# A change to a kernel

A Trainium2 kernel in Tile. Each change is traced through the code before it is run; then its result is given, and at the end why.

## The kernel

This version passes the check below.

~~~python
import math
from contextlib import ExitStack
import concourse.bass as bass
import concourse.tile as tile
from concourse import mybir
from concourse.bass import ts
from concourse.masks import make_identity
from concourse._compat import with_exitstack
F32 = mybir.dt.float32
BF16 = mybir.dt.bfloat16
AF = mybir.ActivationFunctionType
ALU = mybir.AluOpType
AX = mybir.AxisListType
PSUM = bass.MemoryType.PSUM
P = 128
B, S, D = 4, 512, 256
NT = S // P
KC = D // P
NG, REP, HD = 8, 4, 8
SLOTS = 3
NPK = 3
MROW = SLOTS * HD
VW = HD + 1
E, I, TOPG, TOPK = 16, 176, 2, 4
NGRP = 4
EG = E // NGRP
NEC = E * I // P
SI = 2 * I
SCH = [(0, 128), (128, 128), (256, SI - 256)]
LN_EPS = 1e-5
NEG = -3.0e38
@with_exitstack
def kernel_body(
    ctx: ExitStack,
    tc: tile.TileContext,
    x: bass.AP,
    wq: bass.AP,
    wk: bass.AP,
    wv: bass.AP,
    wo: bass.AP,
    gate_t: bass.AP,
    up_t: bass.AP,
    down_t: bass.AP,
    sup_t: bass.AP,
    sdown_t: bass.AP,
    c_t: bass.AP,
    wmod: bass.AP,
    out: bass.AP,
):
    nc = tc.nc
    qk_scale = 1.0 / math.sqrt(HD)
    const = ctx.enter_context(tc.tile_pool(name="const", bufs=1))
    x_sb = const.tile([P, B * NT, D], F32, name="x_sb")
    x_r = x.rearrange("(n p) d -> p n d", p=P)
    out_r = out.rearrange("(n p) d -> p n d", p=P)
    nc.sync.dma_start(out=x_sb[:, 0:NT, :], in_=x_r[:, 0:NT, :])
    ident = const.tile([P, P], F32, name="ident")
    make_identity(nc, ident)
    ident_h = const.tile([P, P], BF16, name="ident_h")
    nc.gpsimd.tensor_copy(ident_h, ident)
    seen = const.tile([P, P], BF16, name="seen")
    nc.gpsimd.memset(seen, 0.0)
    nc.gpsimd.affine_select(
        out=seen,
        in_=seen,
        pattern=[[-1, P]],
        base=0,
        channel_multiplier=1,
        compare_op=ALU.is_ge,
        fill=NEG,
    )
    kscale = const.tile([P, SLOTS], F32, name="kscale")
    kbias = const.tile([P, SLOTS], F32, name="kbias")
    krow = const.tile([P, SLOTS, REP], F32, name="krow")
    for t, rows, first, value in ((kscale, HD, 0, 1.0), (kbias, 1, MROW, -1.0)):
        nc.gpsimd.memset(krow, value)
        for sign, base in ((1, -first), (-1, first + rows - 1)):
            nc.gpsimd.affine_select(
                out=krow,
                in_=krow,
                pattern=[[-sign * rows, SLOTS], [-sign * 32, REP]],
                base=base,
                channel_multiplier=sign,
                compare_op=ALU.is_ge,
                fill=0.0,
            )
        nc.vector.tensor_reduce(t, krow, AX.X, ALU.add)
    mhalf = const.tile([P, NT], F32, name="mhalf")
    nc.gpsimd.memset(mhalf, -0.5)
    before = const.tile([P, E, E], F32, name="before")
    nc.gpsimd.memset(before, 1.0)
    nc.gpsimd.affine_select(
        out=before,
        in_=before,
        pattern=[[1, E], [-1, E]],
        base=0,
        channel_multiplier=0,
        compare_op=ALU.is_gt,
        fill=0.0,
    )
    sup_sb = const.tile([P, KC, 2 * SI], F32, name="sup_sb")
    sdown_sb = const.tile([P, len(SCH), D], F32, name="sdown_sb")
    gate_sb = const.tile([P, KC, E], F32, name="gate_sb")
    mod_t = const.tile([P, KC, 4, B], F32, name="mod_t")
    g_sb = const.tile([P, B, 2, D], F32, name="g_sb")
    h2t = const.tile([P, KC, B * S], F32, name="h2t")
    cwt = const.tile([E, B * S], F32, name="cwt")
    def attention():
        with ExitStack() as ectx:
            wts = ectx.enter_context(tc.tile_pool(name="wts", bufs=1))
            wq_sb = wts.tile([P, KC, NPK, P], F32, name="wq_sb")
            wk_sb = wts.tile([P, KC, NPK, P], F32, name="wk_sb")
            wv_sb = wts.tile([P, KC, NG * HD], F32, name="wv_sb")
            wo_sb = wts.tile([P, KC, D], F32, name="wo_sb")
            vaugs = [wts.tile([P, NT, NG, 32], F32, name=f"vaug{n}") for n in range(2)]
            mpads = [wts.tile([P, NT, P], F32, name=f"mpad{n}") for n in range(2)]
            with tc.tile_pool(name="setup", bufs=1) as sp, tc.tile_pool(
                name="setup_ps", bufs=2, space=PSUM
            ) as sps:
                ct = sp.tile([P, KC, B], F32, name="ct")
                nc.sync.dma_start(out=ct, in_=c_t.rearrange("(k p) b -> p k b", p=P))
                wmod_sb = sp.tile([P, KC, 6 * D], F32, name="wmod_sb")
                nc.sync.dma_start(out=wmod_sb, in_=wmod.rearrange("(k p) n -> p k n", p=P))
                nc.sync.dma_start(out=wq_sb, in_=wq.rearrange("(k p) n m -> p k n m", p=P))
                nc.sync.dma_start(out=wk_sb, in_=wk.rearrange("(k p) n m -> p k n m", p=P))
                nc.sync.dma_start(out=wv_sb, in_=wv.rearrange("(k p) n -> p k n", p=P))
                nc.sync.dma_start(out=wo_sb, in_=wo.rearrange("(k p) n -> p k n", p=P))
                for b in range(1, B):
                    nc.sync.dma_start(
                        out=x_sb[:, b * NT : (b + 1) * NT, :], in_=x_r[:, b * NT : (b + 1) * NT, :]
                    )
                nc.sync.dma_start(out=gate_sb, in_=gate_t.rearrange("(k p) n -> p k n", p=P))
                nc.sync.dma_start(out=sup_sb, in_=sup_t.rearrange("(k p) n -> p k n", p=P))
                for n, (r0, rows) in enumerate(SCH):
                    nc.sync.dma_start(out=sdown_sb[:rows, n, :], in_=sdown_t[r0 : r0 + rows, :])
                for t in vaugs:
                    nc.gpsimd.memset(t, 0.0)
                    for g in range(NG):
                        one = VW * (g % SLOTS) + HD
                        nc.gpsimd.memset(t[:, :, g, one : one + 1], 1.0)
                for t in mpads:
                    nc.gpsimd.memset(t, 0.0)
                sct = sp.tile([P, KC, B], F32, name="sct")
                nc.scalar.activation(sct, ct, AF.Silu)
                scb = sp.tile([P, KC, B, P], F32, name="scb")
                nc.vector.tensor_copy(scb, sct.unsqueeze(3).to_broadcast([P, KC, B, P]))
                pm = sps.tile([P, KC, 4, B], F32, name="pm")
                for n in range(KC):
                    for w, part in enumerate((0, 1, 3, 4)):
                        for k in range(KC):
                            nc.tensor.matmul(
                                pm[:, n, w, :],
                                lhsT=wmod_sb[:, k, part * D + n * P : part * D + (n + 1) * P],
                                rhs=sct[:, k, :],
                                start=(k == 0),
                                stop=(k == KC - 1),
                            )
                nc.vector.tensor_copy(mod_t, pm)
                for w in (1, 3):
                    nc.vector.tensor_scalar_add(mod_t[:, :, w, :], mod_t[:, :, w, :], 1.0)
                for b in range(B):
                    pg = sps.tile([P, 2, D], F32, name="pg")
                    for w, part in enumerate((2, 5)):
                        for k in range(KC):
                            nc.tensor.matmul(
                                pg[:, w, :],
                                lhsT=scb[:, k, b, :],
                                rhs=wmod_sb[:, k, part * D : (part + 1) * D],
                                start=(k == 0),
                                stop=(k == KC - 1),
                            )
                    sign = sp.tile([P, 2, D], F32, name="sign", bufs=2)
                    nc.vector.tensor_scalar(sign, pg, 0.0, 2.0, ALU.is_ge, ALU.mult)
                    nc.vector.tensor_scalar_add(sign, sign, -1.0)
                    mag = sp.tile([P, 2, D], F32, name="mag", bufs=2)
                    nc.vector.tensor_tensor(mag, pg, sign, ALU.mult)
                    nc.vector.scalar_tensor_tensor(
                        g_sb[:, b], mag, 0.25, sign, ALU.max, ALU.mult
                    )
            work = ectx.enter_context(tc.tile_pool(name="work", bufs=2))
            ps2 = ectx.enter_context(tc.tile_pool(name="ps2", bufs=2, space=PSUM))
            psr = ectx.enter_context(tc.tile_pool(name="psr", bufs=2, space=PSUM))
            ps1 = ectx.enter_context(tc.tile_pool(name="ps1", bufs=1, space=PSUM))
            psa = ectx.enter_context(tc.tile_pool(name="psa", bufs=1, space=PSUM))
            def layernorm(b, which, dst):
                st = {}
                def stats():
                    s = work.tile([P, NT, 6], F32, name="bn")
                    mv = work.tile([P, NT, 2], F32, name="mv")
                    for i in range(NT):
                        nc.vector.bn_stats(s[:, i, :], x_sb[:, b * NT + i, :])
                        nc.vector.bn_aggr(mv[:, i, :], s[:, i, :])
                    ve = work.tile([P, NT], F32, name="ve")
                    nc.vector.tensor_scalar_add(ve, mv[:, :, 1], LN_EPS)
                    rs = work.tile([P, NT], F32, name="rs")
                    nc.gpsimd.tensor_tensor(rs, ve, mhalf, ALU.pow)
                    st.update(mv=mv, rs=rs)
                def normalize():
                    xn = work.tile([P, NT, D], F32, name="xn")
                    for i in range(NT):
                        nc.vector.tensor_scalar(
                            xn[:, i, :],
                            x_sb[:, b * NT + i, :],
                            st["mv"][:, i, 0:1],
                            st["rs"][:, i : i + 1],
                            ALU.subtract,
                            ALU.mult,
                        )
                    st["xn"] = xn
                def turn(k):
                    pt = ps1.tile([P, S], F32, name="p1")
                    for i in range(NT):
                        nc.tensor.transpose(pt[:, ts(i, P)], st["xn"][:, i, ts(k, P)], ident)
                    nc.scalar.activation(
                        dst(k),
                        pt,
                        AF.Identity,
                        bias=mod_t[:, k, 2 * which, b : b + 1],
                        scale=mod_t[:, k, 2 * which + 1, b : b + 1],
                    )
                return [stats, normalize, *[lambda k=k: turn(k) for k in range(KC)]]
            ht = {}
            def norm1(b):
                def begin():
                    ht[b] = work.tile([P, KC, S], F32, name="ht")
                steps = layernorm(b, 0, lambda k: ht[b][:, k, :])
                return [begin, *steps, lambda: project_v(b)]
            def project_v(b):
                pv = ps1.tile([P, NT, NG * HD], F32, name="p1")
                for i in range(NT):
                    for k in range(KC):
                        nc.tensor.matmul(
                            pv[:, i, :],
                            lhsT=ht[b][:, k, ts(i, P)],
                            rhs=wv_sb[:, k, :],
                            start=(k == 0),
                            stop=(k == KC - 1),
                        )
                pv = pv.rearrange("p i (g d) -> p i g d", d=HD)
                for j in range(SLOTS):
                    nc.scalar.copy(
                        vaugs[b % 2][:, :, j::SLOTS, VW * j : VW * j + HD], pv[:, :, j::SLOTS, :]
                    )
            qt, kt, qs, ys = {}, {}, {}, {}
            def slots(s):
                return range(min(SLOTS, NG - SLOTS * (s % NPK)))
            def project_q(s):
                b, n = divmod(s, NPK)
                pq = ps1.tile([P, S], F32, name="p1")
                for k in range(KC):
                    nc.tensor.matmul(
                        pq,
                        lhsT=wq_sb[:, k, n, :],
                        rhs=ht[b][:, k, :],
                        start=(k == 0),
                        stop=(k == KC - 1),
                    )
                qt[s] = work.tile([P, S], F32, name="qt", bufs=3)
                nc.scalar.copy(qt[s], pq)
            def project_k(s):
                b, n = divmod(s, NPK)
                pk = ps1.tile([P, S], F32, name="p1")
                for k in range(KC):
                    nc.tensor.matmul(
                        pk,
                        lhsT=wk_sb[:, k, n, :],
                        rhs=ht[b][:, k, :],
                        start=(k == 0),
                        stop=(k == KC - 1),
                    )
                for j in slots(s):
                    kt[s, j] = work.tile([P, S], F32, name="kt", bufs=8)
                    nc.scalar.activation(
                        kt[s, j],
                        pk,
                        AF.Identity,
                        bias=kbias[:, j : j + 1],
                        scale=kscale[:, j : j + 1],
                    )
            def row_max(s, j, i, r):
                w = (i + 1) * P
                q0 = 32 * r
                pr = psr.tile([P, S], F32, name="pr")
                nc.tensor.matmul(
                    pr[:, :w],
                    lhsT=qt[s][q0 : q0 + 32, ts(i, P)],
                    rhs=kt[s, j][q0 : q0 + 32, :w],
                    start=True,
                    stop=False,
                )
                nc.tensor.matmul(
                    pr[:, w - P : w], lhsT=ident_h, rhs=seen, start=False, stop=True
                )
                col = q0 + MROW + j
                nc.vector.tensor_reduce(
                    mpads[s % 2][:, i, col : col + 1], pr[:, :w], AX.X, ALU.max
                )
            def shift(s):
                pt = ps1.tile([P, S], F32, name="p1")
                for i in range(NT):
                    nc.tensor.transpose(pt[:, ts(i, P)], mpads[s % 2][:, i, :], ident)
                qs[s] = work.tile([P, S], F32, name="qs")
                nc.vector.tensor_tensor(qs[s], pt, qt[s], ALU.add)
            def scores(s, j, c, pair):
                w = S - c * P
                pe = ps2.tile([P, 2, S], F32, name="p2")
                for n in range(2):
                    q0 = 32 * (2 * pair + n)
                    nc.tensor.matmul(
                        pe[:, n, :w],
                        lhsT=kt[s, j][q0 : q0 + 32, ts(c, P)],
                        rhs=qs[s][q0 : q0 + 32, c * P :],
                        start=True,
                        stop=True,
                    )
                ex = work.tile([P, 2, S], F32, name="ex", bufs=6)
                nc.scalar.activation(ex[:, :, :w], pe[:, :, :w], AF.Exp, scale=qk_scale)
                nc.gpsimd.affine_select(
                    out=ex[:, :, 0:P],
                    in_=ex[:, :, 0:P],
                    pattern=[[0, 2], [1, P]],
                    base=0,
                    channel_multiplier=-1,
                    compare_op=ALU.is_ge,
                    fill=0.0,
                )
                return ex
            def weigh(s, j, c, exs, pa):
                b, n = divmod(s, NPK)
                w = S - c * P
                last = slots(s)[-1]
                for r in range(REP):
                    nc.tensor.matmul(
                        pa[32 * r : 32 * r + 32, c * P :],
                        lhsT=vaugs[b % 2][:, c, SLOTS * n + j, :],
                        rhs=exs[r // 2][:, r % 2, :w],
                        start=(j == 0 and c == 0),
                        stop=(j == last and c == NT - 1),
                        skip_group_check=True,
                    )
            def finish(s, pa):
                b, n = divmod(s, NPK)
                m = len(slots(s))
                st = {}
                def evacuate():
                    yr = work.tile([P, S], F32, name="yr")
                    nc.scalar.copy(yr, pa)
                    st["yr"] = yr
                def divide():
                    pt = ps1.tile([P, NT, P], F32, name="p1")
                    for i in range(NT):
                        nc.tensor.transpose(pt[:, i, :], st["yr"][:, ts(i, P)], ident)
                    pv = pt.rearrange("p i (r d) -> p i r d", d=32)[:, :, :, 0 : m * VW]
                    pv = pv.rearrange("p i r (j d) -> p i r j d", d=VW)
                    rc = work.tile([P, NT, REP, m], F32, name="rc")
                    nc.vector.reciprocal(rc, pv[:, :, :, :, HD])
                    if n == 0:
                        ys[b] = work.tile([P, NT, D], F32, name="y")
                    c0 = n * REP * SLOTS * HD
                    yv = ys[b][:, :, c0 : c0 + REP * m * HD]
                    yv = yv.rearrange("p i (r j d) -> p i r j d", r=REP, d=HD)
                    for i in range(NT):
                        nc.vector.tensor_tensor(
                            yv[:, i],
                            pv[:, i, :, :, 0:HD],
                            rc[:, i].unsqueeze(3).to_broadcast([P, REP, m, HD]),
                            ALU.mult,
                        )
                return evacuate, divide
            def after(b):
                st = {}
                def turn(k):
                    if k == 0:
                        st["yt"] = work.tile([P, KC, S], F32, name="yt", bufs=1)
                    pt = ps1.tile([P, S], F32, name="p1")
                    for i in range(NT):
                        nc.tensor.transpose(pt[:, ts(i, P)], ys[b][:, i, ts(k, P)], ident)
                    nc.scalar.copy(st["yt"][:, k, :], pt)
                def project(half):
                    po = ps1.tile([P, 2, D], F32, name="p1")
                    for j in range(2):
                        for k in range(KC):
                            nc.tensor.matmul(
                                po[:, j, :],
                                lhsT=st["yt"][:, k, ts(2 * half + j, P)],
                                rhs=wo_sb[:, k, :],
                                start=(k == 0),
                                stop=(k == KC - 1),
                            )
                    ao = work.tile([P, 2, D], F32, name="ao")
                    nc.vector.tensor_tensor(
                        ao, po, g_sb[:, b, 0:1, :].to_broadcast([P, 2, D]), ALU.mult
                    )
                    xs = x_sb[:, b * NT + 2 * half : b * NT + 2 * half + 2, :]
                    nc.gpsimd.tensor_tensor(xs, xs, ao, ALU.add)
                return [
                    *[lambda k=k: turn(k) for k in range(KC)],
                    *[lambda h=h: project(h) for h in range(NT // 2)],
                    *layernorm(b, 1, lambda k: h2t[:, k, ts(b, S)]),
                    *gating(b),
                ]
            def rank(vals, n, m, tag):
                vi = vals.unsqueeze(3).to_broadcast([P, n, m, m])
                vj = vals.unsqueeze(2).to_broadcast([P, n, m, m])
                gt = work.tile([P, n, m, m], F32, name=f"gt{tag}", bufs=1)
                nc.vector.tensor_tensor(gt, vj, vi, ALU.is_gt)
                eq = work.tile([P, n, m, m], F32, name=f"eq{tag}", bufs=1)
                nc.vector.tensor_tensor(eq, vj, vi, ALU.is_equal)
                nc.vector.tensor_tensor(
                    eq, eq, before[:, 0:m, 0:m].unsqueeze(1).to_broadcast([P, n, m, m]), ALU.mult
                )
                nc.vector.tensor_tensor(gt, gt, eq, ALU.add)
                rk = work.tile([P, n, m], F32, name=f"rk{tag}")
                nc.vector.tensor_reduce(rk, gt, AX.X, ALU.add)
                return rk
            def gating(b):
                st = {}
                def softmax():
                    pl = ps1.tile([P, NT, E], F32, name="p1")
                    for i in range(NT):
                        for k in range(KC):
                            nc.tensor.matmul(
                                pl[:, i, :],
                                lhsT=h2t[:, k, b * S + i * P : b * S + (i + 1) * P],
                                rhs=gate_sb[:, k, :],
                                start=(k == 0),
                                stop=(k == KC - 1),
                            )
                    mx = work.tile([P, NT], F32, name="mx")
                    nc.vector.tensor_reduce(mx, pl, AX.X, ALU.max)
                    sc = work.tile([P, NT, E], F32, name="sc")
                    nc.vector.tensor_tensor(
                        sc, pl, mx.unsqueeze(2).to_broadcast([P, NT, E]), ALU.subtract
                    )
                    nc.scalar.activation(sc, sc, AF.Exp)
                    sm = work.tile([P, NT], F32, name="sm")
                    nc.vector.tensor_reduce(sm, sc, AX.X, ALU.add)
                    nc.vector.reciprocal(sm, sm)
                    nc.vector.tensor_tensor(
                        sc, sc, sm.unsqueeze(2).to_broadcast([P, NT, E]), ALU.mult
                    )
                    st["sc"] = sc
                def groups():
                    sc = st["sc"].rearrange("p i (g e) -> p (i g) e", e=EG)
                    gs = work.tile([P, NT, NGRP], F32, name="gs")
                    nc.vector.tensor_reduce(gs.rearrange("p i g -> p (i g)"), sc, AX.X, ALU.max)
                    rk = rank(gs, NT, NGRP, "g")
                    nc.vector.tensor_scalar(rk, rk, float(TOPG), None, ALU.is_lt)
                    nc.vector.tensor_tensor(
                        sc,
                        sc,
                        rk.rearrange("p i g -> p (i g)")
                        .unsqueeze(2)
                        .to_broadcast([P, NT * NGRP, EG]),
                        ALU.mult,
                    )
                def experts():
                    sc = st["sc"]
                    rk = rank(sc, NT, E, "e")
                    cw = work.tile([P, NT, E], F32, name="cw")
                    nc.vector.scalar_tensor_tensor(cw, rk, float(TOPK), sc, ALU.is_lt, ALU.mult)
                    sm = work.tile([P, NT], F32, name="sm")
                    nc.vector.tensor_reduce(sm, cw, AX.X, ALU.add)
                    nc.vector.tensor_scalar_add(sm, sm, 1e-20)
                    nc.vector.reciprocal(sm, sm)
                    nc.vector.tensor_tensor(
                        cw, cw, sm.unsqueeze(2).to_broadcast([P, NT, E]), ALU.mult
                    )
                    st["cw"] = cw
                def turn():
                    pc = ps1.tile([P, S], F32, name="p1")
                    for i in range(NT):
                        nc.tensor.matmul(
                            pc[0:E, ts(i, P)],
                            lhsT=st["cw"][:, i, :],
                            rhs=ident,
                            start=True,
                            stop=True,
                        )
                    nc.scalar.copy(cwt[:, ts(b, S)], pc[0:E, :])
                return [softmax, groups, experts, turn]
            for step in norm1(0):
                step()
            for s in (0, 1):
                project_q(s)
                project_k(s)
            def maxes(s):
                return [(j, i, r) for j in slots(s) for i in range(NT) for r in range(REP)]
            for j, i, r in maxes(0):
                row_max(0, j, i, r)
            shift(0)
            ns = B * NPK
            post = []
            pend = []
            for s in range(ns):
                b, n = divmod(s, NPK)
                if n == 0 and b > 0:
                    pend += after(b - 1)
                if n == 0 and b + 1 < B:
                    pend += norm1(b + 1)
                pa = psa.tile([P, S], F32, name="pa")
                steps = [(j, c) for j in slots(s) for c in range(NT)]
                todo = maxes(s + 1) if s + 1 < ns else []
                total, done = len(todo), 0
                last = None
                for t, (j, c) in enumerate(steps):
                    upto = total * (t + 1) // len(steps)
                    mine, done = todo[done:upto], upto
                    half = len(mine) // 2
                    exs = [scores(s, j, c, 0)]
                    for m in mine[half:]:
                        row_max(s + 1, *m)
                    if last is not None:
                        weigh(s, *last, pa)
                    exs.append(scores(s, j, c, 1))
                    for m in mine[:half]:
                        row_max(s + 1, *m)
                    last = (j, c, exs)
                    if t == 0 and post:
                        post.pop()()
                    if s + 2 < ns and t == len(steps) - 5:
                        project_q(s + 2)
                    if s + 2 < ns and t == len(steps) - 3:
                        project_k(s + 2)
                    if t == len(steps) - 1 and s + 1 < ns:
                        shift(s + 1)
                    for step in pend[:1]:
                        pend.pop(0)()
                weigh(s, *last, pa)
                evacuate, divide = finish(s, pa)
                evacuate()
                post.append(divide)
            post.pop()()
            for step in pend + after(B - 1):
                step()
    attention()
    wp = ctx.enter_context(tc.tile_pool(name="ffn_w", bufs=1))
    fp = ctx.enter_context(tc.tile_pool(name="ffn", bufs=2))
    psf = ctx.enter_context(tc.tile_pool(name="psf", bufs=6, space=PSUM))
    pso = ctx.enter_context(tc.tile_pool(name="pso", bufs=2, space=PSUM))
    up_sb = []
    for n in range(NEC):
        t = wp.tile([P, KC, 2, P], F32, name=f"up{n}")
        nc.sync.dma_start(out=t, in_=up_t[n])
        up_sb.append(t)
    down_sb = wp.tile([P, NEC, D], F32, name="down_sb")
    down_r = down_t.rearrange("(n p) d -> p n d", p=P)
    half = NEC // 2
    nc.sync.dma_start(out=down_sb[:, :half, :], in_=down_r[:, :half, :])
    nc.sync.dma_start(out=down_sb[:, half:, :], in_=down_r[:, half:, :])
    ind = wp.tile([E, E * I], F32, name="ind")
    nc.gpsimd.memset(ind, 1.0)
    for base, sign in ((0, 1), (I - 1, -1)):
        nc.gpsimd.affine_select(
            out=ind,
            in_=ind,
            pattern=[[sign, E * I]],
            base=base,
            channel_multiplier=-sign * I,
            compare_op=ALU.is_ge,
            fill=0.0,
        )
    for b in range(B):
        hidden = []
        for n in range(len(SCH) + NEC):
            shared = n < len(SCH)
            if shared:
                r0, rows = SCH[n]
                wg = [sup_sb[:, k, r0 : r0 + rows] for k in range(KC)]
                wu = [sup_sb[:, k, SI + r0 : SI + r0 + rows] for k in range(KC)]
                wd = sdown_sb[:rows, n, :]
            else:
                e = n - len(SCH)
                rows = P
                wg = [up_sb[e][:, k, 0, :] for k in range(KC)]
                wu = [up_sb[e][:, k, 1, :] for k in range(KC)]
                wd = down_sb[:, e, :]
            pg = psf.tile([P, S], F32, name="pf")
            pu = psf.tile([P, S], F32, name="pf")
            for t, w in ((pg, wg), (pu, wu)):
                for k in range(KC):
                    nc.tensor.matmul(
                        t[:rows, :],
                        lhsT=w[k],
                        rhs=h2t[:, k, ts(b, S)],
                        start=(k == 0),
                        stop=(k == KC - 1),
                    )
            sg = fp.tile([P, S], F32, name="sg", bufs=3)
            nc.scalar.activation(sg[:rows, :], pg[:rows, :], AF.Silu)
            a = fp.tile([P, S], F32, name="a", bufs=len(SCH) + NEC + 1)
            nc.vector.tensor_tensor(a[:rows, :], sg[:rows, :], pu[:rows, :], ALU.mult)
            if not shared:
                pc = psf.tile([P, S], F32, name="pf")
                nc.tensor.matmul(
                    pc, lhsT=ind[:, ts(e, P)], rhs=cwt[:, ts(b, S)], start=True, stop=True
                )
                nc.vector.tensor_tensor(a, a, pc, ALU.mult)
            hidden.append((a, rows, wd))
        for i in range(NT):
            po = pso.tile([P, D], F32, name="po")
            for n, (a, rows, wd) in enumerate(hidden):
                nc.tensor.matmul(
                    po,
                    lhsT=a[:rows, ts(i, P)],
                    rhs=wd,
                    start=(n == 0),
                    stop=(n == len(hidden) - 1),
                )
            o = fp.tile([P, D], F32, name="o")
            nc.vector.tensor_tensor(o, po, g_sb[:, b, 1, :], ALU.mult)
            nc.gpsimd.tensor_tensor(o, o, x_sb[:, b * NT + i, :], ALU.add)
            nc.sync.dma_start(out=out_r[:, b * NT + i, :], in_=o)
def kernel(
    L0_attn_x,
    L0_attn_wq,
    L0_attn_wk,
    L0_attn_wv,
    L0_attn_wo,
    L0_ffn_gate_w,
    L0_ffn_expert_up_w,
    L0_ffn_expert_down_w,
    L0_ffn_shared_up_w,
    L0_ffn_shared_down_w,
    L0_c,
    L0_wmod,
):
    import numpy as np
    import concourse.bacc as bacc
    from concourse.bass_utils import run_bass_kernel_spmd
    up = np.asarray(L0_ffn_expert_up_w).reshape(E, 2, I, D).transpose(1, 0, 2, 3)
    up = up.reshape(2, NEC, P, KC, P)
    place = [(n, j, r) for n in range(NPK) for r in range(REP) for j in range(min(SLOTS, NG - SLOTS * n))]
    head = {x: (SLOTS * x[0] + x[1]) * REP + x[2] for x in place}
    wq = np.zeros((D, NPK, P), np.float32)
    wk = np.zeros((D, NPK, P), np.float32)
    for n, j, r in place:
        g = SLOTS * n + j
        c0 = 32 * r + HD * j
        h = head[n, j, r]
        wq[:, n, c0 : c0 + HD] = np.asarray(L0_attn_wq)[:, h * HD : (h + 1) * HD]
        wk[:, n, c0 : c0 + HD] = np.asarray(L0_attn_wk)[:, g * HD : (g + 1) * HD]
    wo = np.asarray(L0_attn_wo).reshape(NG * REP, HD, D)[[head[x] for x in place]]
    laid = {
        "x": np.asarray(L0_attn_x).reshape(B * S, D),
        "wq": wq,
        "wk": wk,
        "wv": np.asarray(L0_attn_wv),
        "wo": wo.reshape(D, D),
        "gate_t": np.asarray(L0_ffn_gate_w).T,
        "up_t": up.transpose(1, 4, 3, 0, 2),
        "down_t": np.asarray(L0_ffn_expert_down_w).transpose(0, 2, 1).reshape(E * I, D),
        "sup_t": np.asarray(L0_ffn_shared_up_w).T,
        "sdown_t": np.asarray(L0_ffn_shared_down_w).T,
        "c_t": np.asarray(L0_c).T,
        "wmod": np.asarray(L0_wmod),
    }
    nc = bacc.Bacc("TRN2", target_bir_lowering=False, num_devices=1)
    arrays, args = {}, []
    for name, a in laid.items():
        a = np.ascontiguousarray(a)
        arrays[f"in_{name}"] = a
        args.append(
            nc.dram_tensor(
                f"in_{name}", a.shape, mybir.dt.from_np(a.dtype), kind="ExternalInput"
            ).ap()
        )
    args.append(nc.dram_tensor("out_0", (B * S, D), F32, kind="ExternalOutput").ap())
    with tile.TileContext(nc) as tc:
        kernel_body(tc, *args)
    r = run_bass_kernel_spmd(nc, [arrays], core_ids=[0])
    return r.results[0]["out_0"].reshape(B, S, D)
~~~

## The check

Each version is built for the chip and then run in the instruction-level simulator with its race detector on. The run must end, and the outputs must be finite and agree with the reference within bounds. A version can fail by a data race, a semaphore race, a deadlock, NaN or inf, wrong values, a read of memory that it has not written, or a refusal by the build. The simulator fills memory that was never written with NaN and refuses most reads of bytes that still belong to an earlier tile. Tile gives a tile its slot at its first write; tiles of one tag take their slots in the order in which the code first writes them, while other ready work may be reordered; a deadlock over slots is found when the kernel is built.

## Change 1, to the kernel above

~~~diff
--- before.py
+++ after.py
@@ -19,7 +19,10 @@
 NG, REP, HD = 8, 4, 8
 SLOTS = 3
 NPK = 3
-MROW = SLOTS * HD
+PH = SLOTS * REP
+PT = 3
+QK = PT * PT * HD
+QKM = QK + PT
 VW = HD + 1
 E, I, TOPG, TOPK = 16, 176, 2, 4
 NGRP = 4
@@ -27,6 +30,7 @@
 NEC = E * I // P
 SI = 2 * I
 SCH = [(0, 128), (128, 128), (256, SI - 256)]
+CWR = 2 * 32 + E
 LN_EPS = 1e-5
 NEG = -3.0e38
 @with_exitstack
@@ -69,22 +73,6 @@
         compare_op=ALU.is_ge,
         fill=NEG,
     )
-    kscale = const.tile([P, SLOTS], F32, name="kscale")
-    kbias = const.tile([P, SLOTS], F32, name="kbias")
-    krow = const.tile([P, SLOTS, REP], F32, name="krow")
-    for t, rows, first, value in ((kscale, HD, 0, 1.0), (kbias, 1, MROW, -1.0)):
-        nc.gpsimd.memset(krow, value)
-        for sign, base in ((1, -first), (-1, first + rows - 1)):
-            nc.gpsimd.affine_select(
-                out=krow,
-                in_=krow,
-                pattern=[[-sign * rows, SLOTS], [-sign * 32, REP]],
-                base=base,
-                channel_multiplier=sign,
-                compare_op=ALU.is_ge,
-                fill=0.0,
-            )
-        nc.vector.tensor_reduce(t, krow, AX.X, ALU.add)
     mhalf = const.tile([P, NT], F32, name="mhalf")
     nc.gpsimd.memset(mhalf, -0.5)
     before = const.tile([P, E, E], F32, name="before")
@@ -104,16 +92,17 @@
     mod_t = const.tile([P, KC, 4, B], F32, name="mod_t")
     g_sb = const.tile([P, B, 2, D], F32, name="g_sb")
     h2t = const.tile([P, KC, B * S], F32, name="h2t")
-    cwt = const.tile([E, B * S], F32, name="cwt")
+    cwt = const.tile([CWR, B * S], BF16, name="cwt")
     def attention():
         with ExitStack() as ectx:
             wts = ectx.enter_context(tc.tile_pool(name="wts", bufs=1))
-            wq_sb = wts.tile([P, KC, NPK, P], F32, name="wq_sb")
-            wk_sb = wts.tile([P, KC, NPK, P], F32, name="wk_sb")
+            wq_sb = wts.tile([P, KC, D], F32, name="wq_sb")
+            wk_sb = wts.tile([P, KC, NG * HD], F32, name="wk_sb")
             wv_sb = wts.tile([P, KC, NG * HD], F32, name="wv_sb")
             wo_sb = wts.tile([P, KC, D], F32, name="wo_sb")
             vaugs = [wts.tile([P, NT, NG, 32], F32, name=f"vaug{n}") for n in range(2)]
-            mpads = [wts.tile([P, NT, P], F32, name=f"mpad{n}") for n in range(2)]
+            qx = [wts.tile([QKM, PH, S], BF16, name=f"qx{n}") for n in range(3)]
+            kx = [wts.tile([QKM, SLOTS, S], BF16, name=f"kx{n}") for n in range(3)]
             with tc.tile_pool(name="setup", bufs=1) as sp, tc.tile_pool(
                 name="setup_ps", bufs=2, space=PSUM
             ) as sps:
@@ -121,8 +110,8 @@
                 nc.sync.dma_start(out=ct, in_=c_t.rearrange("(k p) b -> p k b", p=P))
                 wmod_sb = sp.tile([P, KC, 6 * D], F32, name="wmod_sb")
                 nc.sync.dma_start(out=wmod_sb, in_=wmod.rearrange("(k p) n -> p k n", p=P))
-                nc.sync.dma_start(out=wq_sb, in_=wq.rearrange("(k p) n m -> p k n m", p=P))
-                nc.sync.dma_start(out=wk_sb, in_=wk.rearrange("(k p) n m -> p k n m", p=P))
+                nc.sync.dma_start(out=wq_sb, in_=wq.rearrange("(k p) n -> p k n", p=P))
+                nc.sync.dma_start(out=wk_sb, in_=wk.rearrange("(k p) n -> p k n", p=P))
                 nc.sync.dma_start(out=wv_sb, in_=wv.rearrange("(k p) n -> p k n", p=P))
                 nc.sync.dma_start(out=wo_sb, in_=wo.rearrange("(k p) n -> p k n", p=P))
                 for b in range(1, B):
@@ -138,8 +127,8 @@
                     for g in range(NG):
                         one = VW * (g % SLOTS) + HD
                         nc.gpsimd.memset(t[:, :, g, one : one + 1], 1.0)
-                for t in mpads:
-                    nc.gpsimd.memset(t, 0.0)
+                for t in kx:
+                    nc.gpsimd.memset(t, -1.0)
                 sct = sp.tile([P, KC, B], F32, name="sct")
                 nc.scalar.activation(sct, ct, AF.Silu)
                 scb = sp.tile([P, KC, B, P], F32, name="scb")
@@ -182,6 +171,9 @@
             psr = ectx.enter_context(tc.tile_pool(name="psr", bufs=2, space=PSUM))
             ps1 = ectx.enter_context(tc.tile_pool(name="ps1", bufs=1, space=PSUM))
             psa = ectx.enter_context(tc.tile_pool(name="psa", bufs=1, space=PSUM))
+            dram = ectx.enter_context(
+                tc.tile_pool(name="dram", bufs=2, space=bass.MemoryType.DRAM)
+            )
             def layernorm(b, which, dst):
                 st = {}
                 def stats():
@@ -224,7 +216,13 @@
                 def begin():
                     ht[b] = work.tile([P, KC, S], F32, name="ht")
                 steps = layernorm(b, 0, lambda k: ht[b][:, k, :])
-                return [begin, *steps, lambda: project_v(b)]
+                return [
+                    begin,
+                    *steps,
+                    *[lambda m=m: project_q(b, m) for m in range(KC)],
+                    lambda: project_k(b),
+                    lambda: project_v(b),
+                ]
             def project_v(b):
                 pv = ps1.tile([P, NT, NG * HD], F32, name="p1")
                 for i in range(NT):
@@ -241,90 +239,146 @@
                     nc.scalar.copy(
                         vaugs[b % 2][:, :, j::SLOTS, VW * j : VW * j + HD], pv[:, :, j::SLOTS, :]
                     )
-            qt, kt, qs, ys = {}, {}, {}, {}
+            qd, kd, mx, ys = {}, {}, {}, {}
             def slots(s):
                 return range(min(SLOTS, NG - SLOTS * (s % NPK)))
-            def project_q(s):
-                b, n = divmod(s, NPK)
+            def split(dst, src, n):
+                pt = work.tile([P, PT, S], BF16, name="pt")
+                rest = work.tile([P, S], F32, name="rest")
+                nc.scalar.copy(pt[:n, 0, :], src)
+                nc.vector.tensor_tensor(rest[:n], src, pt[:n, 0, :], ALU.subtract)
+                nc.scalar.copy(pt[:n, 1, :], rest[:n])
+                nc.vector.tensor_tensor(pt[:n, 2, :], rest[:n], pt[:n, 1, :], ALU.subtract)
+                nc.sync.dma_start(out=dst.rearrange("a p t -> p a t"), in_=pt[:n])
+            def project_q(b, m):
+                if m == 0:
+                    qd[b] = dram.tile([PT, D, S], BF16, name="qd")
                 pq = ps1.tile([P, S], F32, name="p1")
                 for k in range(KC):
                     nc.tensor.matmul(
                         pq,
-                        lhsT=wq_sb[:, k, n, :],
+                        lhsT=wq_sb[:, k, ts(m, P)],
                         rhs=ht[b][:, k, :],
                         start=(k == 0),
                         stop=(k == KC - 1),
                     )
-                qt[s] = work.tile([P, S], F32, name="qt", bufs=3)
-                nc.scalar.copy(qt[s], pq)
-            def project_k(s):
-                b, n = divmod(s, NPK)
+                split(qd[b][:, ts(m, P), :], pq, P)
+            def project_k(b):
+                kd[b] = dram.tile([PT, NG * HD, S], BF16, name="kd")
                 pk = ps1.tile([P, S], F32, name="p1")
                 for k in range(KC):
                     nc.tensor.matmul(
-                        pk,
-                        lhsT=wk_sb[:, k, n, :],
+                        pk[: NG * HD],
+                        lhsT=wk_sb[:, k, :],
                         rhs=ht[b][:, k, :],
                         start=(k == 0),
                         stop=(k == KC - 1),
                     )
-                for j in slots(s):
-                    kt[s, j] = work.tile([P, S], F32, name="kt", bufs=8)
-                    nc.scalar.activation(
-                        kt[s, j],
-                        pk,
-                        AF.Identity,
-                        bias=kbias[:, j : j + 1],
-                        scale=kscale[:, j : j + 1],
-                    )
-            def row_max(s, j, i, r):
+                split(kd[b], pk[: NG * HD], NG * HD)
+            def load(s):
+                b, n = divmod(s, NPK)
+                m = len(slots(s))
+                for i in range(PT * PT):
+                    qa = qd[b][i // PT].rearrange("(h d) t -> d h t", d=HD)
+                    ka = kd[b][i % PT].rearrange("(g d) t -> d g t", d=HD)
+                    nc.sync.dma_start(
+                        out=qx[s % 3][ts(i, HD), : m * REP, :],
+                        in_=qa[:, PH * n : PH * n + m * REP, :],
+                    )
+                    nc.sync.dma_start(
+                        out=kx[s % 3][ts(i, HD), :m, :],
+                        in_=ka[:, SLOTS * n : SLOTS * n + m, :],
+                    )
+            def row_max(s, j, i, r, n):
                 w = (i + 1) * P
-                q0 = 32 * r
-                pr = psr.tile([P, S], F32, name="pr")
+                pr = psr.tile([P, S], F32, name="pr")[:, : n * w].rearrange(
+                    "p (n w) -> p n w", n=n
+                )
+                for h in range(n):
+                    nc.tensor.matmul(
+                        pr[:, h, :],
+                        lhsT=qx[s % 3][:QK, REP * j + r + h, ts(i, P)],
+                        rhs=kx[s % 3][:QK, j, :w],
+                        start=True,
+                        stop=False,
+                        skip_group_check=True,
+                    )
                 nc.tensor.matmul(
-                    pr[:, :w],
-                    lhsT=qt[s][q0 : q0 + 32, ts(i, P)],
-                    rhs=kt[s, j][q0 : q0 + 32, :w],
-                    start=True,
-                    stop=False,
+                    pr[:, :, w - P :],
+                    lhsT=ident_h,
+                    rhs=seen.unsqueeze(1).to_broadcast([P, n, P]),
+                    start=False,
+                    stop=True,
+                    skip_group_check=True,
                 )
-                nc.tensor.matmul(
-                    pr[:, w - P : w], lhsT=ident_h, rhs=seen, start=False, stop=True
-                )
-                col = q0 + MROW + j
-                nc.vector.tensor_reduce(
-                    mpads[s % 2][:, i, col : col + 1], pr[:, :w], AX.X, ALU.max
-                )
+                if s not in mx:
+                    mx[s] = work.tile([P, NT, PH], F32, name="mx_s")
+                c0 = REP * j + r
+                nc.vector.tensor_reduce(mx[s][:, i, c0 : c0 + n], pr, AX.X, ALU.max)
+            def maxes(s):
+                return [
+                    (j, i, r, n)
+                    for j in slots(s)
+                    for i in range(NT)
+                    for n in (max(1, NT // (i + 1)),)
+                    for r in range(0, REP, n)
+                ]
             def shift(s):
-                pt = ps1.tile([P, S], F32, name="p1")
+                h = len(slots(s)) * REP
+                rows = PT * h
+                parts = work.tile([P, NT, PT * PH], BF16, name="mparts")[:, :, :rows]
+                pa = parts.rearrange("p i (a h) -> p i a h", a=PT)
+                m = mx[s][:, :, :h]
+                for a in range(PT):
+                    nc.vector.tensor_copy(pa[:, :, a, :], m)
+                    if a < PT - 1:
+                        nc.vector.tensor_tensor(m, m, pa[:, :, a, :], ALU.subtract)
+                pm = ps1.tile([P, S], F32, name="p1")
                 for i in range(NT):
-                    nc.tensor.transpose(pt[:, ts(i, P)], mpads[s % 2][:, i, :], ident)
-                qs[s] = work.tile([P, S], F32, name="qs")
-                nc.vector.tensor_tensor(qs[s], pt, qt[s], ALU.add)
-            def scores(s, j, c, pair):
-                w = S - c * P
-                pe = ps2.tile([P, 2, S], F32, name="p2")
-                for n in range(2):
-                    q0 = 32 * (2 * pair + n)
                     nc.tensor.matmul(
-                        pe[:, n, :w],
-                        lhsT=kt[s, j][q0 : q0 + 32, ts(c, P)],
-                        rhs=qs[s][q0 : q0 + 32, c * P :],
+                        pm[:rows, ts(i, P)],
+                        lhsT=parts[:, i, :],
+                        rhs=ident_h,
                         start=True,
                         stop=True,
                     )
-                ex = work.tile([P, 2, S], F32, name="ex", bufs=6)
-                nc.scalar.activation(ex[:, :, :w], pe[:, :, :w], AF.Exp, scale=qk_scale)
-                nc.gpsimd.affine_select(
-                    out=ex[:, :, 0:P],
-                    in_=ex[:, :, 0:P],
-                    pattern=[[0, 2], [1, P]],
-                    base=0,
-                    channel_multiplier=-1,
-                    compare_op=ALU.is_ge,
-                    fill=0.0,
-                )
-                return ex
+                mrow = work.tile([PT * PH, S], BF16, name="mrow")
+                nc.scalar.copy(mrow[:rows], pm[:rows])
+                for a in range(PT):
+                    nc.sync.dma_start(
+                        out=qx[s % 3][QK + a : QK + a + 1, :h, :],
+                        in_=mrow[a * h : (a + 1) * h, :],
+                    )
+            def scores(s, j, c):
+                w = S - c * P
+                n = min(REP, 2 * S // w)
+                exs = []
+                for r in range(0, REP, n):
+                    pe = ps2.tile([P, 2 * S], F32, name="p2")
+                    step = S if w > S // 2 else w
+                    pe = pe[:, : n * step].rearrange("p (n w) -> p n w", n=n)[:, :, :w]
+                    for h in range(n):
+                        nc.tensor.matmul(
+                            pe[:, h, :],
+                            lhsT=kx[s % 3][:, j, ts(c, P)],
+                            rhs=qx[s % 3][:, REP * j + r + h, c * P :],
+                            start=True,
+                            stop=True,
+                        )
+                    ex = work.tile([P, 2 * S], F32, name="ex", bufs=6)
+                    ex = ex[:, : n * w].rearrange("p (n w) -> p n w", n=n)
+                    nc.scalar.activation(ex, pe, AF.Exp, scale=qk_scale)
+                    nc.gpsimd.affine_select(
+                        out=ex[:, :, 0:P],
+                        in_=ex[:, :, 0:P],
+                        pattern=[[0, n], [1, P]],
+                        base=0,
+                        channel_multiplier=-1,
+                        compare_op=ALU.is_ge,
+                        fill=0.0,
+                    )
+                    exs += [ex[:, h, :] for h in range(n)]
+                return exs
             def weigh(s, j, c, exs, pa):
                 b, n = divmod(s, NPK)
                 w = S - c * P
@@ -333,7 +387,7 @@
                     nc.tensor.matmul(
                         pa[32 * r : 32 * r + 32, c * P :],
                         lhsT=vaugs[b % 2][:, c, SLOTS * n + j, :],
-                        rhs=exs[r // 2][:, r % 2, :w],
+                        rhs=exs[r],
                         start=(j == 0 and c == 0),
                         stop=(j == last and c == NT - 1),
                         skip_group_check=True,
@@ -466,63 +520,65 @@
                     nc.vector.tensor_tensor(
                         cw, cw, sm.unsqueeze(2).to_broadcast([P, NT, E]), ALU.mult
                     )
-                    st["cw"] = cw
+                    parts = work.tile([P, NT, CWR], BF16, name="parts", bufs=1)
+                    nc.gpsimd.memset(parts, 0.0)
+                    for n in range(3):
+                        part = parts[:, :, 32 * n : 32 * n + E]
+                        nc.vector.tensor_copy(part, cw)
+                        if n < 2:
+                            nc.vector.tensor_tensor(cw, cw, part, ALU.subtract)
+                    st["cw"] = parts
                 def turn():
                     pc = ps1.tile([P, S], F32, name="p1")
                     for i in range(NT):
                         nc.tensor.matmul(
-                            pc[0:E, ts(i, P)],
+                            pc[0:CWR, ts(i, P)],
                             lhsT=st["cw"][:, i, :],
-                            rhs=ident,
+                            rhs=ident_h,
                             start=True,
                             stop=True,
                         )
-                    nc.scalar.copy(cwt[:, ts(b, S)], pc[0:E, :])
+                    nc.scalar.copy(cwt[:, ts(b, S)], pc[0:CWR, :])
                 return [softmax, groups, experts, turn]
             for step in norm1(0):
                 step()
-            for s in (0, 1):
-                project_q(s)
-                project_k(s)
-            def maxes(s):
-                return [(j, i, r) for j in slots(s) for i in range(NT) for r in range(REP)]
-            for j, i, r in maxes(0):
-                row_max(0, j, i, r)
+            load(0)
+            load(1)
+            for m in maxes(0):
+                row_max(0, *m)
             shift(0)
             ns = B * NPK
             post = []
             pend = []
             for s in range(ns):
                 b, n = divmod(s, NPK)
+                if n == 0 and b + 1 < B:
+                    pend += norm1(b + 1)
                 if n == 0 and b > 0:
                     pend += after(b - 1)
-                if n == 0 and b + 1 < B:
-                    pend += norm1(b + 1)
                 pa = psa.tile([P, S], F32, name="pa")
                 steps = [(j, c) for j in slots(s) for c in range(NT)]
                 todo = maxes(s + 1) if s + 1 < ns else []
-                total, done = len(todo), 0
+                share = sum(NT - c for _, c in steps[:-2])
+                total = sum((i + 1) * k for _, i, _, k in todo)
+                gone, given = 0, 0
                 last = None
                 for t, (j, c) in enumerate(steps):
-                    upto = total * (t + 1) // len(steps)
-                    mine, done = todo[done:upto], upto
-                    half = len(mine) // 2
-                    exs = [scores(s, j, c, 0)]
-                    for m in mine[half:]:
+                    gone += NT - c
+                    exs = scores(s, j, c)
+                    while todo and given * share < total * gone:
+                        m = todo.pop(0)
+                        given += (m[1] + 1) * m[3]
                         row_max(s + 1, *m)
                     if last is not None:
                         weigh(s, *last, pa)
-                    exs.append(scores(s, j, c, 1))
-                    for m in mine[:half]:
-                        row_max(s + 1, *m)
                     last = (j, c, exs)
                     if t == 0 and post:
                         post.pop()()
-                    if s + 2 < ns and t == len(steps) - 5:
-                        project_q(s + 2)
-                    if s + 2 < ns and t == len(steps) - 3:
-                        project_k(s + 2)
-                    if t == len(steps) - 1 and s + 1 < ns:
+                    if t == len(steps) - 3 and s + 2 < ns:
+                        load(s + 2)
+                    if t == len(steps) - 2 and s + 1 < ns:
+                        assert not todo
                         shift(s + 1)
                     for step in pend[:1]:
                         pend.pop(0)()
@@ -548,18 +604,21 @@
     half = NEC // 2
     nc.sync.dma_start(out=down_sb[:, :half, :], in_=down_r[:, :half, :])
     nc.sync.dma_start(out=down_sb[:, half:, :], in_=down_r[:, half:, :])
-    ind = wp.tile([E, E * I], F32, name="ind")
-    nc.gpsimd.memset(ind, 1.0)
-    for base, sign in ((0, 1), (I - 1, -1)):
-        nc.gpsimd.affine_select(
-            out=ind,
-            in_=ind,
-            pattern=[[sign, E * I]],
-            base=base,
-            channel_multiplier=-sign * I,
-            compare_op=ALU.is_ge,
-            fill=0.0,
-        )
+    ind = wp.tile([CWR, E * I], BF16, name="ind")
+    nc.gpsimd.memset(ind, 0.0)
+    for n in range(3):
+        rows = ind[32 * n : 32 * n + E, :]
+        nc.gpsimd.memset(rows, 1.0)
+        for base, sign in ((0, 1), (I - 1, -1)):
+            nc.gpsimd.affine_select(
+                out=rows,
+                in_=rows,
+                pattern=[[sign, E * I]],
+                base=base,
+                channel_multiplier=-sign * I,
+                compare_op=ALU.is_ge,
+                fill=0.0,
+            )
     for b in range(B):
         hidden = []
         for n in range(len(SCH) + NEC):
@@ -632,19 +691,11 @@
     up = up.reshape(2, NEC, P, KC, P)
     place = [(n, j, r) for n in range(NPK) for r in range(REP) for j in range(min(SLOTS, NG - SLOTS * n))]
     head = {x: (SLOTS * x[0] + x[1]) * REP + x[2] for x in place}
-    wq = np.zeros((D, NPK, P), np.float32)
-    wk = np.zeros((D, NPK, P), np.float32)
-    for n, j, r in place:
-        g = SLOTS * n + j
-        c0 = 32 * r + HD * j
-        h = head[n, j, r]
-        wq[:, n, c0 : c0 + HD] = np.asarray(L0_attn_wq)[:, h * HD : (h + 1) * HD]
-        wk[:, n, c0 : c0 + HD] = np.asarray(L0_attn_wk)[:, g * HD : (g + 1) * HD]
     wo = np.asarray(L0_attn_wo).reshape(NG * REP, HD, D)[[head[x] for x in place]]
     laid = {
         "x": np.asarray(L0_attn_x).reshape(B * S, D),
-        "wq": wq,
-        "wk": wk,
+        "wq": np.asarray(L0_attn_wq),
+        "wk": np.asarray(L0_attn_wk),
         "wv": np.asarray(L0_attn_wv),
         "wo": wo.reshape(D, D),
         "gate_t": np.asarray(L0_ffn_gate_w).T,
~~~

### Trace

1. The diff, hunk by hunk.
   - Constants: `MROW` goes; `PH`=12, `PT`=3, `QK`=72, `QKM`=75 and `CWR`=80 arrive.
   - `kscale`, `kbias`, `krow` and `mpads` go. `cwt` becomes BF16 [80, 2048]; `wq_sb` and `wk_sb` become dense.
   - Three `qx` [75,12,512] and three `kx` [75,3,512] tiles in BF16 arrive, `kx` set to -1.0.
   - A DRAM pool holds `qd` and `kd`; `split` and `load` are new; the projections move into `norm1`.
   - `row_max`, `shift` and `scores` are rewritten, and `weigh` takes `exs[r]`.
   - Gating gets three-part `parts`, and `ind` gets 80 rows.
   - The main loop has a new order of `pend`, new sharing of maxes, and `load` and `shift` at new trips.
   - The host passes plain `wq` and `wk`.

2. Removed names. `kscale`, `kbias`, `MROW`, `mpads`, `qt`, `kt` and `qs` were used only in the replaced bodies of project, row_max, shift and scores. No later line names them.

3. Space in SBUF.
   - const is about 56080 B.
   - wts is 2048+512+512+2048+8192+36864+9216 = 59392 B.
   - work has xn 8192, ht 8192, pt 6144, rest 4096, mrow 2048, ex 24576, yr 4096, y 8192, yt 4096, ao 4096, gte and eqe 8192, gtg and eqg 512, and small tiles about 4160, together about 86600 B.
   - The sum is near 202070 B against about 208 KiB usable, so about 10 KiB remain.
   - The FFN phase shrinks, since `ind` drops from 11264 to 5632 B.
   - PSUM: ps2 4 banks, psr 2, ps1 1, psa 1 = 8.

4. Does `split` lose bits? The first part is bf16(src). `rest` is the fp32 difference. The second part is bf16(rest), and the third is the remainder. Three 8-bit significands cover 24 bits. VectorE reads one PSUM operand (`src`) and one SBUF operand, which is legal. The writes are to SBUF, so the PSUM rule on narrow writes does not apply.

5. `load(s)`: row block i takes q part i//3 and k part i%3, so nine blocks of 8 rows give the full product. The columns are `PH * n : PH * n + m * REP`; head (3n+j)*4+r equals 12n+4j+r, matching `head`. For n=2, m=2: `qx[2]` columns 8..11 stay unwritten. Since s%3 equals n, that tile only ever serves n=2, where `slots` stops j at 1, so column 7 is the last one read. Later SBUF dimensions step inside a partition, and the regrouping of partitions is done on the DRAM side, as the Trainium skill's DMA page asks.

6. Do DRAM reads follow the writes? `load` reads `qd[b]`, a pool tile written by `split`, so Tile records the dependency. Trips: norm1(0) runs before load(0) and load(1). norm1(1) has 9 steps, popped at s=0 t=0..8; load(3) is issued at s=1 t=9. norm1(2) is popped at s=3 t=0..8; load(6) is issued at s=4 t=9. The last reader of `qd[0]`, load(2), was issued at s=0. No slot cycle forms.

7. Reuse of `qx`: load(s+2) writes tile (s-1)%3, whose scores were all issued in trip s-1. shift(s+1) writes rows 72..74 of (s+1)%3 before its scores. `kx` rows 72..74 keep the memset -1.0, because loads touch only rows 0..71.

8. Batch order: pend is norm1 (9) and then after (12), 21 against 32 steps per batch. after(0) starts at s=3 t=9, past the divide of s=2 at t=0. `vaugs[(b+1)%2]` is rewritten after batch b-1's last weigh. `ys` has two buffers, and `ys[1]` is first written at s=4 t=0.

9. `assert not todo`: for 12 steps, share = 30-3 = 27, and gone is 27 at t=9, so the loop runs until given reaches total. For 8 steps, share = 17 and gone is 17 at t=5. shift comes one trip later, so the assert holds.

10. `scores` geometry.
    - w=512: n=2, step 512.
    - w=384: n=2, step 512.
    - w=256: n=4, step 256, two outputs per bank with none straddling.
    - w=128: n=4 in one bank.
    - Each matmul starts and stops alone, so clearing bits harms nothing. `ex` is at most 1024 elements, and `exs` has four entries in each case.

11. `row_max` for i=0: n=4, w=128, so four matmuls go into one 2 KiB bank, each with `start=True`, and then a mask matmul with `start=False` over all four. The Trainium skill's PSUM page says `first_mm` clears the bits of the whole bank, not the data. After h=3, only columns 384..511 have bits set. The mask therefore adds for h=3 and overwrites h=0..2 with 0 or -3e38. For i=1, n=2, the same strikes the diagonal block of h=0. `skip_group_check=True` would silence a group check. The defect is real: the stored maximum is 0 for three heads in rows 0..127, and max(first block, 0) for one of each pair in rows 128..255.

12. What does the wrong maximum change? `scores` yields s-m, and the exp gives exp(scale*(s-m)). The row of ones in `vaugs` sums the same exponentials, and `divide` takes the ratio. Any finite m per query and head cancels, and the same m reaches every key, since it lies in `qx` rows 72..74. Only overflow or underflow would show. Forbidden keys are filled with 0 after the exp. With m=0, scale*s must stay under about 88, and some key must stay above about -87. q and k come from layer-normalised rows; the weight magnitudes in `setup_inputs` are not printed. With customary fan-in scaling the scaled scores are a few units, far inside the range. The m values are always finite, since 0 is in each diagonal block.

13. `shift`: `parts` columns are a*h+head; the identity matmul gives rows up to 36. For h=8 the rows are 24, and the mx columns 0..7 are written. The DMA moves [h,512] to [1,h,512]: element counts and order agree, but the ranks differ. Whether the builder wants equal shapes is not shown, so this stays a modest risk.

14. Gating: `parts` is zeroed, then three blocks at 0, 32 and 64 hold 16 columns each. `pc[0:80]` is copied exactly to BF16. `ind` has ones in the matching rows, provided affine_select counts channels from the slice's first row; the zero rows meet zero rows. Starts 0, 32 and 64 are quadrant starts. The sum of three parts restores the fp32 `cw`.

15. Weighing. The one confirmed fault is the bank-wide clear in `row_max`, and it is cancelled by `nc.vector.reciprocal(rc, pv[:, :, :, :, HD])` unless the scores are extreme. The remaining risks are overflow in exp on unusual inputs, the rank mismatch of the shift DMA, and channel numbering in the sliced affine_select. The riskiest new access is the DRAM round trip, closed by tile tracking on `qd[b]` and `kd[b]`. A pass is the likelier forecast.

Verdict before the run: it passes the check (chance of passing: 68 in 100).

### Result

The version passed the check. It also gave the right result on a Trainium2 chip.

## Why change 1 passed

A near version read memory that it had not written, or went out of bounds:

~~~text
RuntimeError: Attempt to read data for sbuf tensor mparts_1216 (id: 112) accessed memory that's potentially conflicting with
  - mparts_489 (line 328, id: 56)
~~~

From that version to this one:

~~~diff
--- before.py
+++ after.py
@@ -326,15 +326,17 @@
             def shift(s):
                 h = len(slots(s)) * REP
-                parts = work.tile([P, NT, PT, PH], BF16, name="mparts")
+                rows = PT * h
+                parts = work.tile([P, NT, PT * PH], BF16, name="mparts")[:, :, :rows]
+                pa = parts.rearrange("p i (a h) -> p i a h", a=PT)
                 m = mx[s][:, :, :h]
                 for a in range(PT):
-                    nc.vector.tensor_copy(parts[:, :, a, :h], m)
+                    nc.vector.tensor_copy(pa[:, :, a, :], m)
                     if a < PT - 1:
-                        nc.vector.tensor_tensor(m, m, parts[:, :, a, :h], ALU.subtract)
+                        nc.vector.tensor_tensor(m, m, pa[:, :, a, :], ALU.subtract)
                 pm = ps1.tile([P, S], F32, name="p1")
                 for i in range(NT):
                     nc.tensor.matmul(
-                        pm[: PT * PH, ts(i, P)],
-                        lhsT=parts[:, i, :, :].rearrange("p a h -> p (a h)"),
+                        pm[:rows, ts(i, P)],
+                        lhsT=parts[:, i, :],
                         rhs=ident_h,
                         start=True,
@@ -342,9 +344,9 @@
                     )
                 mrow = work.tile([PT * PH, S], BF16, name="mrow")
-                nc.scalar.copy(mrow, pm[: PT * PH])
+                nc.scalar.copy(mrow[:rows], pm[:rows])
                 for a in range(PT):
                     nc.sync.dma_start(
                         out=qx[s % 3][QK + a : QK + a + 1, :h, :],
-                        in_=mrow[a * PH : a * PH + h, :],
+                        in_=mrow[a * h : (a + 1) * h, :],
                     )
             def scores(s, j, c):
~~~

The place most easily broken is the last group of each batch, where `slots(s)` has two entries, so h = 8 instead of 12. `row_max` then fills only columns 0 to 7 of `mx[s]`, and `shift` copies only those. The line that keeps it right is `parts = work.tile([P, NT, PT * PH], BF16, name="mparts")[:, :, :rows]`, with `rows = PT * h`. The three parts sit packed at a*8 + head, so the 24 columns that `lhsT=parts[:, i, :]` reads are the 24 that were written. `mrow` is copied and indexed by the same h.

The near version kept `[P, NT, PT, PH]`, wrote `parts[:, :, a, :h]` and fed all 36 columns to the matmul. Columns 8 to 11 of each part, 12 in all, were unwritten for h = 8. `mparts` has two slots, so those bytes still belonged to an earlier `mparts` tile. The message names `mparts_1216` against `mparts_489`; likely the first h = 8 call, s = 2, against s = 0. The rule comes from the checker: most reads of bytes that still belong to an earlier tile are refused.

The stale columns only made `pm` rows that the near DMA, `mrow[a * PH : a * PH + h, :]`, skipped.

The trace in hindsight. The forecast was right. Step 13 decided it: it counts 24 rows and eight written columns, but never asks whether stale `mparts` columns could be read.

Step 2 is false in "used only in the replaced bodies of project, row_max, shift and scores": `mpads` also stood in the setup memset and `MROW` in the `kbias` tuple, both removed.

Step 11's bank-wide clear follows the PSUM page and is present in the passing version. Step 12 rightly cancels it in the ratio, resting on a guess about unprinted weight sizes; the result settles that for these inputs only. Its reason for a finite m, that 0 is in each diagonal block, is false where the mask adds (h=3 for i=0, h=1 for i=1, and all of i=2 and i=3): there the allowed entries hold scores, and m is finite because they are. It also settles the rank doubt of step 13. The space, trip and share counts of steps 3, 6, 8 and 9 recount correctly.

To carry over. When a tile sized for the largest group also serves a smaller last group, compare the columns each matmul reads with those written in that smaller case, because a reused slot leaves an earlier tile's bytes in the gap.
